# A change to a kernel

A Trainium2 kernel in raw Bass. Each change is traced through the code before it is run; then its result is given, and at the end why.

## The inputs

From the reference program:

~~~python
kernel_name = 'mk_xattn_ffn_d2_seqx_r4_8c0225'
~~~

The reference program's inputs, by name, type and shape:

~~~text
x: float32 [8, 256, 512]
ctx_512: float32 [8, 256, 128]
L0_xattn_Wq: float32 [512, 512]
L0_xattn_Wkv_expand: float32 [1024, 128]
L0_xattn_Wout: float32 [512, 512]
L0_ffn_W1: float32 [2048, 512]
L0_ffn_W2: float32 [512, 2048]
L1_xattn_Wq: float32 [2048, 512]
L1_xattn_w_kc_q: float32 [16, 128, 384]
L1_xattn_w_kc_kv: float32 [16, 128, 128]
L1_xattn_W_qr: float32 [16, 384, 64]
L1_xattn_W_kr: float32 [16, 128, 64]
L1_xattn_Wo: float32 [512, 2048]
L1_ffn_router_w: float32 [8, 512]
L1_ffn_down_w: float32 [8, 16, 512]
L1_ffn_up_w: float32 [8, 512, 16]
~~~

## The kernel

This version passes the check below. Parts that the changes do not touch are left out, as marked.

~~~python
from contextlib import ExitStack
import concourse.bass as bass
from concourse import mybir
F32 = mybir.dt.float32
# ... lines 5 to 10 stand in the diff
P = 128
B, S, D = 8, 256, 512
TPB = S // P
TILES = B * TPB
DC = D // P
CTX = 128
DMA = 16
EPS = 1e-5
H0, HD0 = 16, 32
GROUPS = H0 // 4
F = 2048
FC = F // P
MAGIC = 1.5 * 2.0 ** 23
H1, R1 = 16, 64
PAIRS = H1 // 2
E, EI = 8, 16
G = E * EI
def products(pe, out, pairs, start=True, stop=True):
    last = None
    for n, (lh, ll, rh, rl) in enumerate(pairs):
        pe.matmul(out, ll, rh, start=start and n == 0, stop=False)
        pe.matmul(out, lh, rl, start=False, stop=False)
        last = pe.matmul(out, lh, rh, start=False, stop=stop and n == len(pairs) - 1)
    return last
def f32(ap):
    return ap.bitcast(F32)
class Memory:
    def __init__(self, nc, phase):
        self.nc, self.phase, self.stack = nc, phase, ExitStack()
    def __enter__(self):
        self.stack.__enter__()
        return self
    def __exit__(self, *a):
        return self.stack.__exit__(*a)
    def sb(self, name, shape, dt=F32):
        return self.stack.enter_context(self.nc.sbuf_tensor(f"{self.phase}_{name}", shape, dt))
    def ps(self, name, shape, dt=F32):
        return self.stack.enter_context(self.nc.psum_tensor(f"{self.phase}_{name}", shape, dt))
    def sem(self, name):
        return self.stack.enter_context(self.nc.semaphore(f"{self.phase}_{name}"))
    def block(self):
        return self.nc.Block()
class Store:
    UNIT = 4 * 1024
    def __init__(self, nc, memory, units):
        self.nc, self.offset = nc, -(-nc.sbuf_base // 32) * 32
        memory.sb("store", [P, units * self.UNIT // 4])
    def place(self, name, start, shape, dt=F32):
        return self.nc.alloc_sbuf_tensor_at(name, shape, dt, offset=self.offset + start * self.UNIT)[:]
def tile_stats(dve, x_tile, stats, mean_var):
    dve.bn_stats(stats, x_tile)
    dve.drain()
    return dve.bn_aggr(mean_var, stats)
def inverse_deviations(nc, phase, mv, rstd, loads=(), scale=1.0):
    with Memory(nc, phase) as m:
# ... lines 66 to 69 left out
        with m.block() as block:
            @block.sync
            def _(sp):
                for dst, src, arrived in loads:
                    sp.dma_start(dst, src).then_inc(arrived, DMA)
# ... lines 75 to 88 left out
            def _(act):
                act.wait_ge(var_ready, 1)
                act.activation(dev[:, :], var[:, :], ACT.Sqrt).then_inc(dev_ready, 1)
CH = 4
ACT_POS, DVE_POS = 4, 8
SUM_ACT, SUM_DVE, SIGN_AT = (4, 17), (10, 36), (9, 23)
def quantise_at(i, j):
    return 20 + j if i == 0 else 47 + j if j < 2 else 48 + j
def pool_deviations(pool, mv, rstd, var, sq, power, tiles, scale=1.0):
    pool.tensor_scalar(var[:, :], mv[:, tiles, 1], EPS, None, ALU.add)
    pool.drain()
    pool.tensor_tensor(rstd[:, tiles], var[:, :], power[:, :], ALU.pow)
    pool.drain()
    pool.tensor_tensor(sq[:, :], rstd[:, tiles], rstd[:, tiles], ALU.mult)
    pool.drain()
    pool.tensor_tensor(sq[:, :], sq[:, :], var[:, :], ALU.mult)
    pool.drain()
    pool.tensor_scalar(sq[:, :], sq[:, :], -0.5 * scale, 1.5 * scale, ALU.mult, ALU.add)
    pool.drain()
    pool.tensor_tensor(rstd[:, tiles], rstd[:, tiles], sq[:, :], ALU.mult)
    return pool.drain()
STEPS0 = [["S0", "lnt0+", "pv2'", "T3'", "proj0"],
          ["S1", "pv3'", "proj1", "out0'", "T0"],
          ["S2", "v0", "out1'", "pv0", "proj2", "T1"],
          ["S3", "lnt1+", "v1", "pv1", "proj3", "T2"]]
BEGIN0 = ["lnt0", "lnt1", "proj0", "proj1"]
FIRST0 = [["S0", "proj2'", "proj3'", "lnt0~", "lnt1~", "v0'", "v1'"],
          ["S1", "proj0", "proj1", "T0"],
          ["S2", "v0", "pv0", "proj2", "T1"],
          ["S3", "lnt0+", "lnt1+", "v1", "pv1", "proj3", "T2"]]
END0 = ["pv2'", "T3'", "pv3'", "xt0", "out0'", "out1'"]
MEANS0 = {(2, 1): ["S1", "pv3'", "proj1", "out0'", "mean0", "T0"], (5, 2): ["S2", "v0", "out1'", "pv0", "mean1", "proj2", "T1"]}
BANKS0 = 4
def steps_of_layer0():
    for x in BEGIN0:
        yield x.rstrip("0123"), 0, int(x[-1])
    for b in range(B + 1):
        slots = [END0] if b == B else FIRST0 if b == 0 else STEPS0
        for n, slot in enumerate(slots):
            for x in MEANS0.get((b, n), slot):
                kind, i = x.rstrip("'~+0123"), int(x.strip("'~+")[-1])
                own = b + (1 if kind in ("proj", "v") or "~" in x else 0) + (2 if "+" in x else 0) - (1 if "'" in x else 0)
                if kind == "xt":
                    own = 0
                if not 0 <= own < B:
                    continue
                if kind == "mean":
                    own = 0
                for part in (("TY", "TZ", "TX") if kind == "T" else (kind,)):
                    yield part, own, i
def layer0_attention(nc, io, X, mv, rstd, ident, identb, store, w1, w2, w_mean, early):
    SCALE = float(HD0) ** -0.5
    with Memory(nc, "a") as m:
# ... lines 142 to 156 stand in the diff
        w_raw = [store.place(f"w{i + 1}_raw", 0, [P, CH * F]) for i in range(2)]
        w_src = (io["w1"].rearrange("(c p) n -> p c n", p=P), io["w2"].rearrange("(k c p) n -> k p c n", p=P, k=CH))
        w_in = [[m.sem(f"w{i + 1}_in{k}") for k in range(CH)] for i in range(2)]
        ones, part, total, limit = (m.sb("ones", [P, P]), m.sb("part", [P, 2, 12]), m.sb("total", [P, 2]), m.sb("limit", [P, 2]))
        thrown = store.place("w_thrown", 25, [P, 2 * D], BF16)
        ones_ready, act_summed, w_summed, crossed, limit_ready, signed, quantised, restated = (
            m.sem(n) for n in ("ones_ready", "act_summed", "w_summed", "crossed", "limit_ready", "signed", "quantised", "restated"))
        def quantised_part(i, start, width):
            k, at = start // F, start % F
            flat = w1[:, k, :] if i == 0 else w2[k].rearrange("p c n -> p (c n)")
            return flat[:, at:at + width]
        y = store.place("y0", 26, [P, TPB, D])
        early_xq, early_xqT, early_s1 = early
        early_yr = store.place("early_yr", 27, [P, D])
        early_amax, early_unit, early_scale = (m.sb(n, [P, TPB]) for n in ("early_amax", "early_unit", "early_scale"))
        early_y_ready, early_quant, early_turned = m.sem("early_y_ready"), m.sem("early_quant"), m.sem("early_turned")
        yT_h = m.sb("yT_h0", [P, DC, S], F32R)[:], store.place("a_yT_h1", 19, [P, DC, S], F32R)
        yT_l = m.sb("yT_l0", [P, DC, S], F32R)[:], store.place("a_yT_l1", 20, [P, DC, S], F32R)
        ctx_raw = [m.sb(f"ctx_raw{i}", [P, S]) for i in range(2)]
        cT_h = [m.sb(f"cT_h{i}", [P, S], F32R) for i in range(2)]
        cT_l = [m.sb(f"cT_l{i}", [P, S], F32R) for i in range(2)]
        qk_h, qk_l = m.sb("qk_h", [P, 2, GROUPS, S], F32R), m.sb("qk_l", [P, 2, GROUPS, S], F32R)
        V = [store.place(f"V0_{i}", at, [P, TPB, D]) for i, at in enumerate((27, 18))]
        neg_max, sums, inv = (m.sb(n, [P, 2, 2, 2]) for n in ("neg_max", "sums", "inv"))
        probs = [m.sb(f"probs{i}", [P, 4, 3 * P]) for i in range(2)]
        pT = m.sb("pT", [P, 4, 3 * P])
        c_h, c_l = m.sb("c_h", [P, 4, S], F32R), m.sb("c_l", [P, 4, S], F32R)
        stats = m.sb("stats", [P, TPB, 6])
        s = m.ps("s", [P, 4, D])
        work = [m.ps(f"work{i}", [P, D]) for i in range(BANKS0)]
        ctx_in, ctx_hi, ctx_lo = m.sem("ctx_in"), m.sem("ctx_hi"), m.sem("ctx_lo")
        y_ready, y_turned, y_hi, y_lo = (m.sem(n) for n in ("y_ready", "y_turned", "y_hi", "y_lo"))
        projected, proj_hi, proj_lo = m.sem("projected"), m.sem("proj_hi"), m.sem("proj_lo")
        valued, v_moved = m.sem("valued"), m.sem("v_moved")
        scored, maxed, exped, inverted, normed = (m.sem(n) for n in ("scored", "maxed", "exped", "inverted", "normed"))
        p_turned, k0_copied, k1_copied = m.sem("p_turned"), m.sem("k0_copied"), m.sem("k1_copied")
        weighted, c_hi, c_lo = m.sem("weighted"), m.sem("c_hi"), m.sem("c_lo")
        put_out, added = m.sem("put_out"), m.sem("added")
        steps = [step for step in steps_of_layer0()]
        pieces = [step for step in steps if step[0] != "S"]
        bank_of = {piece: n % BANKS0 for n, piece in enumerate(pieces)}
        held_by = {piece: pieces[n - BANKS0] for n, piece in enumerate(pieces) if n >= BANKS0}
        with m.block() as block:
            @block.sync
            def _(sp):
                x_tiles = io["x"].rearrange("(t p) d -> p t d", p=P)
                wq, wo = (io[name].rearrange("(c p) n -> p c n", p=P) for name in ("wq0", "wo0"))
                def load_x(i):
                    tiles = slice(*loads[i])
                    sp.dma_start(X[:, tiles, :], x_tiles[:, tiles, :]).then_inc(x_in[i], DMA)
                def load_context(b):
                    if b >= 2:
                        sp.wait_ge(ctx_lo, b - 1)
                    sp.dma_start(ctx_raw[b % 2][:, :], io["ctxT"][:, b * S:(b + 1) * S]).then_inc(ctx_in, DMA)
                def load_w2(k):
                    sp.wait_ge(quantised, 4 * (k + 1))
                    sp.dma_start(w_raw[1][:, k * F:(k + 1) * F].rearrange("p (c n) -> p c n", c=FC // CH), w_src[1][k]
                                 ).then_inc(w_in[1][k], DMA)
                load_x(0)
                load_x(1)
                sp.dma_start(ident[:, :], io["ident"]).then_inc(ident_in, DMA)
                for c in range(DC):
                    sp.dma_start(wq_raw[:, c, :], wq[:, c, :]).then_inc(wq_in[c], DMA)
                load_context(0)
# ... lines 221 to 227 stand in the diff
                for i in range(3, len(loads)):
                    load_x(i)
                sp.dma_start(wo_raw, wo).then_inc(wo_in, DMA)
                sp.wait_ge(ctx_in, 2 * DMA)
                load_context(2)
                sp.wait_ge(ctx_in, 3 * DMA)
                load_context(3)
# ... lines 235 to 241 stand in the diff
                for b in range(4, B):
                    sp.wait_ge(ctx_in, b * DMA)
                    load_context(b)
                    if b >= B - 2:
                        load_w2(b - (B - 2))
                load_w2(2)
                load_w2(3)
            @block.tensor
            def _(pe):
                def take_bank(piece):
                    if piece in held_by:
                        kind, b, i = held_by[piece]
                        slot = b * 4 + i
                        if kind == "lnt":
                            pe.wait_ge(y_lo, b * TPB + i + 1)
                        elif kind == "proj":
                            pe.wait_ge(proj_lo, slot + 1)
                        elif kind == "v":
                            pe.wait_ge(v_moved, b * TPB + i + 1)
                        elif kind == "pv":
                            pe.wait_ge(c_lo, slot + 1)
                        elif kind == "out":
                            pe.wait_ge(added, b * TPB + i + 1)
                        elif kind == "mean":
                            pe.wait_ge(limit_ready, i + 1)
                        elif kind == "TX":
                            pe.wait_ge(k1_copied, slot + 1)
                        else:
                            pe.wait_ge(k0_copied, 2 * slot + (1 if kind == "TY" else 2))
                    return work[bank_of[piece]]
                def scores(b, i):
# ... lines 273 to 279 stand in the diff
                        out, tok, keys = slice(t * P, t * P + width), slice(t * P, (t + 1) * P), slice(0, width)
                        for n, (q, k) in enumerate(((qk_l, qk_h), (qk_h, qk_l), (qk_h, qk_h))):
                            for h in range(4):
# ... lines 283 to 291 stand in the diff
                        pe.wait_ge(ident_in, DMA)
                        pe.wait_ge(y0_ready, 1)
                    else:
                        pe.wait_ge(y_ready, (b - 1) * TPB + i + 1)
                    for c in range(DC):
                        last = pe.transpose(out[:, c * P:(c + 1) * P], y[:, i, c * P:(c + 1) * P], ident[:, :])
                    last.then_inc(y_turned, 1)
                def project(b, i, out):
                    h, l, ch, cl = yT_h[b % 2], yT_l[b % 2], cT_h[b % 2], cT_l[b % 2]
                    if i == 0:
                        pe.wait_ge(y_lo, (b + 1) * TPB)
                        if b == 0:
                            pe.wait_ge(wq_lo, DC)
                    cols = slice(i * P, (i + 1) * P)
                    products(pe, out[:, 0:S], [(wq_h[:, c, cols], wq_l[:, c, cols], h[:, c, :], l[:, c, :])
                                               for c in range(DC)])
                    if i == 0:
                        pe.wait_ge(ctx_lo, b + 1)
                        if b == 0:
                            pe.wait_ge(k_lo, 1)
                    products(pe, out[:, S:2 * S], [(wkv_h[:, cols], wkv_l[:, cols], ch[:, :], cl[:, :])]).then_inc(projected, 1)
                def values(b, i, out):
                    pe.wait_ge(ctx_lo, b + 1)
                    if b == 0 and i == 0:
                        pe.wait_ge(v_lo, 1)
                    tok = slice(i * P, (i + 1) * P)
                    products(pe, out[:, :], [(cT_h[b % 2][:, tok], cT_l[b % 2][:, tok], wkv_h[:, D:2 * D], wkv_l[:, D:2 * D])]
                             ).then_inc(valued, 1)
                def turn_probs(kind, b, i, out):
                    slot = b * 4 + i
                    pe.wait_ge(normed, 2 * slot + (1 if kind == "TY" else 2))
                    if kind == "TX":
                        for h in range(4):
                            last = pe.transpose(out[:, h * P:(h + 1) * P], probs[i % 2][:, h, 2 * P:3 * P], ident[:, :])
                    else:
                        for j in range(2):
                            h = j + (2 if kind == "TZ" else 0)
                            for t in range(2):
                                last = pe.transpose(out[:, (2 * j + t) * P:(2 * j + t + 1) * P],
                                                    probs[i % 2][:, h, t * P:(t + 1) * P], ident[:, :])
                    last.then_inc(p_turned, 1)
                def weigh_values(b, i, out):
                    slot = b * 4 + i
                    if i == 0:
                        pe.wait_ge(v_moved, (b + 1) * TPB)
                    pe.wait_ge(k0_copied, 2 * slot + 2)
                    for h in range(4):
                        head, rows = slice((4 * i + h) * HD0, (4 * i + h + 1) * HD0), slice(32 * h, 32 * h + 32)
                        pe.matmul(out[rows, 0:S], V[b % 2][:, 0, head], pT[:, h, 0:S], start=True, stop=False,
                                  tile_position=(0, 32 * h))
                    pe.wait_ge(k1_copied, slot + 1)
                    for h in range(4):
                        head, rows = slice((4 * i + h) * HD0, (4 * i + h + 1) * HD0), slice(32 * h, 32 * h + 32)
                        last = pe.matmul(out[rows, P:S], V[b % 2][:, 1, head], pT[:, h, S:S + P], start=False, stop=True,
                                         tile_position=(0, 32 * h))
                    last.then_inc(weighted, 1)
                def project_out(b, i, out):
# ... lines 349 to 352 left out
                    tok = slice(i * P, (i + 1) * P)
                    products(pe, out[:, :], [(c_h[:, j, tok], c_l[:, j, tok], wo_h[:, j, :], wo_l[:, j, :])
# ... lines 355 to 359 left out
                def turn_early_tokens(out):
                    pe.wait_ge(early_quant, 1)
                    for c in range(DC):
                        last = pe.transpose(out[:, 0:D // 2].bitcast(BF16)[:, c * P:(c + 1) * P], early_xq[0][:, c * P:(c + 1) * P],
                                            identb[:, :])
# ... lines 365 to 387 left out
            def _(act):
# ... lines 389 to 412 left out
                def exponentials(b, i, pair, q):
# ... lines 414 to 418 left out
                    at = slice(q * P, (2 * q + 1) * P)
# ... lines 420 to 464 left out
                for i in range(2):
                    half = slice(i * D, (i + 1) * D)
                    act.wait_ge(wkv_in[i], DMA)
                    act.activation(wkv_h[:, half], wkv_raw[:, half], ACT.Copy).then_inc(wkv_hi, 1)
# ... lines 469 to 512 left out
                    weights_at(b, 2)
                    split_proj(b + 1, 2)
                    copy_probs(b, 1)
                    weights_at(b, 3)
                    if b == 0:
                        split_y(2, 0)
                    split_y(b + 2, 1)
                    exponentials(b, 3, 0, 0)
                    split_c(b, 1)
                    exponentials(b, 3, 0, 1)
                    exponentials(b, 3, 1, 0)
                    exponentials(b, 3, 1, 1)
                    split_proj(b + 1, 3)
                copy_probs(B - 1, 2)
                split_c(B - 1, 2)
                copy_probs(B - 1, 3)
                split_c(B - 1, 3)
                act.wait_ge(early_turned, 1)
                act.activation(early_xqT.rearrange("p c t -> p (c t)"),
                               work[bank_of["xt", 0, 0]][:, 0:D // 2].bitcast(BF16), ACT.Copy)
            @block.gpsimd
            def _(pool):
                def normalise_y(b, i):
                    if not b < B:
                        return
                    pool.wait_ge(y_turned, (b - 1) * TPB + i + 1)
                    tile = b * TPB + i
                    pool.tensor_scalar(y[:, i, :], X[:, tile, :], mv[:, tile, 0:1], rstd[:, tile:tile + 1],
                                       ALU.subtract, ALU.mult).then_inc(y_ready, 1)
                def normalise(b, i):
                    for pair in range(2):
                        pool.wait_ge(inverted, 2 * (b * 4 + i) + pair + 1)
                        for q in range(2):
                            p = probs[i % 2][:, 2 * pair:2 * pair + 2, q * P:(2 * q + 1) * P]
                            last = pool.tensor_tensor(p, p, inv[:, pair, q, :].unsqueeze(2).broadcast_to([P, 2, (q + 1) * P]),
                                                      ALU.mult)
                        last.then_inc(normed, 1)
                def split_wo(c):
                    pool.wait_ge(wo_hi, c + 1)
                    pool.tensor_tensor(wo_l[:, c, :], wo_raw[:, c, :], f32(wo_h[:, c, :]), ALU.subtract).then_inc(wo_lo, 1)
                def deviations(b):
                    pool.wait_ge(measured, b + 1)
                    return pool_deviations(pool, mv, rstd, var, sq, power, slice(b * TPB, b * TPB + TPB), SCALE)
                def early_tokens():
                    pool.wait_ge(y_turned, TILES)
                    for i in range(TPB):
                        pool.tensor_scalar(y[:, i, :], X[:, i, :], mv[:, i, 0:1], rstd[:, i:i + 1], ALU.subtract, ALU.mult
                                           ).then_inc(early_y_ready, 1)
                def feed_forward_deviations(b):
                    pool.wait_ge(restated, b + 1)
                    pool_deviations(pool, mv, rstd, var, sq, power, slice(b * TPB, b * TPB + TPB))
                pool.memset(power[:, :], -0.5)
                pool.memset(ones[:, :], 1.0).then_inc(ones_ready, 1)
# ... lines 566 to 575 stand in the diff
                normalise_y(1, 0)
                normalise_y(1, 1)
                for b in range(B):
                    normalise(b, 0)
                    if b == 0:
                        deviations(2)
                        normalise_y(2, 0)
                        normalise_y(2, 1)
                    normalise(b, 1)
                    if b == 0:
                        for c in range(DC):
                            split_wo(c)
                    if b + 3 < B:
                        deviations(b + 3)
                    if b > 0:
                        normalise_y(b + 3, 0)
                    normalise(b, 2)
                    if b > 0:
                        normalise_y(b + 3, 1)
                    if b == B - 1:
                        early_tokens()
                    normalise(b, 3)
                    if b == 0:
                        normalise_y(3, 0)
                        normalise_y(3, 1)
                    else:
                        feed_forward_deviations(b - 1)
            @block.vector
            def _(dve):
                def split_context(b):
                    if not b < B:
                        return
                    dve.wait_ge(ctx_hi, b + 1)
                    dve.tensor_tensor(cT_l[b % 2][:, :], ctx_raw[b % 2][:, :], f32(cT_h[b % 2][:, :]), ALU.subtract).then_inc(ctx_lo, 1)
                def split_y(b, i):
                    if not b < B:
                        return
                    dve.wait_ge(y_hi, b * TPB + i + 1)
                    tok, out = slice(i * P, (i + 1) * P), work[bank_of["lnt", b, i]]
                    dve.tensor_tensor(yT_l[b % 2][:, :, tok], out[:, :].rearrange("p (c t) -> p c t", c=DC),
                                      f32(yT_h[b % 2][:, :, tok]), ALU.subtract).then_inc(y_lo, 1)
                def split_proj(b, i):
                    if not 0 <= b < B:
                        return
                    dve.wait_ge(proj_hi, b * 4 + i + 1)
                    out = work[bank_of["proj", b, i]]
                    dve.tensor_tensor(qk_l[:, :, i, :], out[:, :].rearrange("p (a t) -> p a t", a=2), f32(qk_h[:, :, i, :]),
                                      ALU.subtract).then_inc(proj_lo, 1)
                def maxima(b, i, pair):
                    if pair == 0:
                        dve.wait_ge(scored, b * 4 + i + 1)
                    for q in range(2):
                        last = dve.tensor_reduce(neg_max[:, pair, q, :], s[:, 2 * pair:2 * pair + 2, q * P:(2 * q + 1) * P],
# ... lines 629 to 724 left out
                dve.tensor_tensor(wkv_l[:, 0:D], wkv_raw[:, 0:D], f32(wkv_h[:, 0:D]), ALU.subtract).then_inc(k_lo, 1)
# ... lines 726 to 810 left out
                def quantise_early_tokens(i):
                    one = slice(i, i + 1)
# ... lines 813 to 832 left out
def layer0_feed_forward(nc, io, X, mv, rstd, identb, w1, w2, mean, early, ahead, ahead_in):
    with Memory(nc, "b") as m:
# ... lines 835 to 863 left out
        with m.block() as block:
            @block.sync
            def _(sp):
                wq, kcq, wqr, kckv = ahead
                sp.dma_start(kcq, io["kcq"].rearrange("h (c p) k -> p h c k", p=P)).then_inc(ahead_in, DMA)
                sp.dma_start(wqr, io["wqr"].rearrange("h (c p) r -> p h c r", p=P)).then_inc(ahead_in, DMA)
                sp.dma_start(wq, io["wq1"].rearrange("(h k) d -> k h d", k=P)).then_inc(ahead_in, DMA)
                sp.dma_start(kckv, io["kckv"].rearrange("h k d -> k h d")).then_inc(ahead_in, DMA)
            @block.tensor
            def _(pe):
                def step(t, par):
                    if has(t, 0):
                        pe.wait_ge(h_quant, t + 1)
                        after(pe, h_copied, 2 * t)
                        for c in range(FC):
                            last = pe.transpose(hT[:, c, :], hq[:, c * P:(c + 1) * P], identb[:, :])
# ... lines 880 to 901 left out
                    if has(t, 3):
# ... lines 903 to 905 left out
                        for c in range(DC):
                            last = pe.transpose(xT[:, c, :], rounded[:, c * P:(c + 1) * P], identb[:, :])
# ... lines 908 to 910 left out
            def _(act):
                def step(t, par):
# ... lines 913 to 922 left out
                    if has(t, 2):
                        for n in range(2):
                            act.wait_ge(upped, 2 * t + n + 5)
                            cols = slice(n * F // 2, (n + 1) * F // 2)
# ... lines 927 to 933 left out
            def _(pool):
                pool.memset(power[:, :], -0.5)
                for t in range(EARLY, TILES):
                    if t == TILES // 2:
                        pool.wait_ge(remeasured, 1)
                        pool_deviations(pool, mv, rstd, var, sq, power, slice(TILES - TPB, TILES))
# ... lines 940 to 1001 left out
def score_weights(nc, A_h, A_l, ahead, ahead_in, ident, loads, kr, kr_h, kr_l, kr_in, tokens_and_context):
    with Memory(nc, "cw") as w:
# ... lines 1004 to 1013 left out
        with w.block() as block:
            @block.sync
            def _(sp):
                for dst, src, arrived in loads[0]:
                    sp.dma_start(dst, src).then_inc(arrived, DMA)
                sp.wait_ge(midT_made, 2)
                for dst, src, arrived in loads[1]:
                    sp.dma_start(dst, src).then_inc(arrived, DMA)
# ... lines 1022 to 1025 left out
            def _(pe):
                pe.wait_ge(ahead_in, 4 * DMA)
                for p in range(PAIRS):
                    out = banks[p // PB][:, p % PB * P:(p % PB + 1) * P]
                    for c in range(3):
                        for i in range(2):
                            last = pe.matmul(out[i * R1:(i + 1) * R1, :], wqr[:, 2 * p + i, c, :], kcq[:, 2 * p + i, c, :],
                                             start=c == 0, stop=c == 2, tile_position=(0, i * R1))
                    if p % PB == PB - 1:
                        last.then_inc(midT_made, 1)
                for g in range(2):
                    pe.wait_ge(midT_moved, g + 1)
                    for p in range(g * PB, (g + 1) * PB):
                        last = pe.transpose(turned[g][:, p % PB * P:(p % PB + 1) * P], midT[:, p, :], ident[:, :])
                    last.then_inc(mid_made, 1)
                def turn_weight(n):
# ... lines 1042 to 1045 left out
                    for p in range(g * PB, (g + 1) * PB):
                        last = pe.transpose(turned[n % 4][:, p % PB * P:(p % PB + 1) * P], AT[:, p, c * P:(c + 1) * P],
                                            ident[:, :])
                    last.then_inc(A_made, 1)
                for p in range(PAIRS):
# ... lines 1051 to 1053 left out
                    for i in range(2):
                        last = pe.matmul(banks[2 + p % 2][i * R1:(i + 1) * R1, :], mid[:, 2 * p + i, :], wq[:, 2 * p + i, :],
                                         start=True, stop=True, tile_position=(0, i * R1))
# ... lines 1057 to 1085 left out
            def _(dve):
                for n in range(2 * DC):
                    cols = slice(n // DC * D, (n // DC + 1) * D)
# ... lines 1089 to 1093 left out
def layer1_attention(nc, io, X, mv, rstd, ident, store, ahead, ahead_in, expert_raw, expert_in, first):
    with Memory(nc, "c") as m:
        A_h, A_l = (store.place(name, at, [P, DC, H1 * R1], F32R) for name, at in (("A_h", 21), ("A_l", 0)))
        VO_h, VO_l = (store.place(name, at, [P, H1, D], F32R) for name, at in (("VO_h", 4), ("VO_l", 12)))
        wo, wo_in = store.place("wo1", 12, [P, H1, D]), m.sem("wo_in")
# ... lines 1099 to 1118 left out
        def tokens_and_context(pool):
            pool.memset(all_power[:, :], -0.5)
            pool.drain()
            pool_deviations(pool, mv, rstd, all_var, all_sq, all_power, slice(0, TILES))
# ... lines 1123 to 1127 left out
        first_context = io["ctx1"][0:1, :, :, :].rearrange("b p a s -> p (b a) s")
        score_weights(nc, A_h, A_l, ahead, ahead_in, ident,
                      (((table[:], io["table"], table_in), (ctx_raw[:], first_context, ctx_in), (kr[:], io["kr"], kr_in)),
                       ((wo, io["wo1"].rearrange("(h k) n -> k h n", k=P), wo_in),)),
# ... lines 1132 to 1134 left out
        own = (slice(0, R1), slice(R1, P))
        neg_max, sums, inv = m.sb("neg_max", [P, 4]), m.sb("sums", [P, 4]), m.sb("inv", [P, 4])
        probs = [store.place(f"probs1_{i}", at, [P, 4, S]) for i, at in enumerate((20, 25))]
        pT_h, pT_l = m.sb("pT_h", [P, 2, 2 * S], F32R), m.sb("pT_l", [P, 2, 2 * S], F32R)
        c_h, c_l = (store.place(name, at, [P, 2 * S], F32R) for name, at in (("c1_h", 26), ("c1_l", 27)))
# ... lines 1140 to 1162 left out
        def b_no(b, slot, what, last=False):
# ... lines 1164 to 1171 left out
        with m.block() as block:
            @block.sync
            def _(sp):
                for dst, name in zip(expert_raw, ("wd", "wu", "iota")):
                    src = io[name].rearrange("(c p) n -> p c n", p=P) if name == "wd" else io[name]
                    sp.dma_start(dst[:], src).then_inc(expert_in, DMA)
                for b in range(1, B):
                    sp.wait_ge(kv_ready, b)
                    sp.dma_start(ctx_raw[:], io["ctx1"][b:b + 1, :, :, :].rearrange("b p a s -> p (b a) s")
                                 ).then_inc(ctx_in, DMA)
            @block.gpsimd
            def _(pool):
# ... lines 1184 to 1187 left out
                def deviations(b):
                    pool.wait_ge(measured, b + 1)
                    pool_deviations(pool, mv, rstd, var, sq, all_power[:, 0:TPB], slice(b * TPB, b * TPB + TPB))
# ... lines 1191 to 1204 left out
                for i, cols in enumerate((slice(0, G + E), slice(G + E, S))):
# ... lines 1206 to 1211 left out
            def _(pe):
                def transpose_y(b, t):
                    bank, made = ((bank_a, a_made), (bank_b, b_made))[t]
                    pe.wait_ge(y_ready, b * TPB + t + 1)
                    for c in range(DC):
                        last = pe.transpose(bank[:, c * P:(c + 1) * P], y[:, t, c * P:(c + 1) * P], ident[:, :])
                    last.then_inc(made, 1)
                def project(par, p, n):
                    pe.wait_ge(a_free, n)
                    cols = slice(p * P, (p + 1) * P)
# ... lines 1222 to 1225 left out
                def scores(b, p, n_proj):
# ... lines 1227 to 1229 left out
                    k = slice(S, 2 * S)
                    for t in range(TPB):
                        q = slice(t * P, (t + 1) * P)
# ... lines 1233 to 1237 left out
                def transpose_probs(s, p):
                    pe.wait_ge(normed, s + 1)
                    for k in range(2):
# ... lines 1241 to 1244 left out
                        for hq in range(4):
                            last = pe.transpose(turn[k][:, hq * P:(hq + 1) * P], probs[p % 2][:, hq, k * P:(k + 1) * P], ident[:, :])
                        last.then_inc(turned, 1)
                def attend(s, par, n):
                    pe.wait_ge(b_free, n)
                    for k in range(2):
                        pe.wait_ge(turn_lo, 2 * s + k + 1)
                        kv = slice(k * P, (k + 1) * P)
# ... lines 1253 to 1314 left out
                for t in range(TPB):
                    for c in range(DC):
                        last = pe.transpose(score[t][:].rearrange("p a s -> p (a s)")[:, c * P:(c + 1) * P],
                                            first_y[0][:, t, c * P:(c + 1) * P], ident[:, :])
# ... lines 1319 to 1391 left out
            def _(dve):
# ... lines 1393 to 1397 left out
                def split_y(t, n):
                    bank, hi, free = ((bank_a, a_hi, a_free), (bank_b, b_hi, b_free))[t]
                    dve.wait_ge(hi, n + 1)
                    cols = slice(t * P, (t + 1) * P)
# ... lines 1402 to 1480 left out
def layer1_experts(nc, out_dram, X, mv, rstd, ident, iota, first):
    GE, WIDTH = G + E, 256
    UP = 3
    with Memory(nc, "d") as m:
# ... lines 1485 to 1491 left out
        chosen, mask = m.sb("chosen", [P, TPB, 2, E]), two("mask", [P, TPB, E])
# ... lines 1493 to 1510 left out
        with m.block() as block:
            @block.sync
            def _(sp):
                dst = out_dram.rearrange("(t p) d -> p t d", p=P)
                for tile in range(TILES):
                    sp.wait_ge(added, tile + 1)
                    sp.dma_start(dst[:, tile, :], X[:, tile, :]).then_inc(stored, DMA)
                sp.wait_ge(stored, TILES * DMA)
            @block.tensor
            def _(pe):
# ... lines 1521 to 1528 left out
                def expert_out(b):
                    pe.wait_ge(g_lo, b + 1)
                    for t in range(TPB):
                        tile, tok = b * TPB + t, slice(t * P, (t + 1) * P)
                        if tile >= UP:
                            pe.wait_ge(added, tile - UP + 1)
                        products(pe, up[tile % UP][:, :], [(g_h[b % 2][:, tok], g_l[b % 2][:, tok], wu_h[:, :], wu_l[:, :])]
                                 ).then_inc(upped, 1)
                def turn_gated(b):
# ... lines 1538 to 1540 left out
                    for t in range(TPB):
                        last = pe.transpose(turn_g[:, t * P:(t + 1) * P], act_h[b % 2][:, t, :], ident[:, :])
                    last.then_inc(g_turned, 1)
                def turn_y(b):
# ... lines 1545 to 1547 left out
                    for t in range(TPB):
                        for c in range(DC):
                            last = pe.transpose(turn[:, t, c, :], y[b % 2][:, t, c * P:(c + 1) * P], ident[:, :])
# ... lines 1551 to 1593 left out
            def _(pool):
# ... lines 1595 to 1598 left out
                def apply_gates(b):
# ... lines 1600 to 1602 left out
                    gates = gate[b % 2][:].rearrange("p t e -> p (t e)").unsqueeze(2).broadcast_to([P, TPB * E, EI])
                    pool.tensor_tensor(units, units, gates, ALU.mult).then_inc(g_ready, 1)
                pool.memset(power[:, :], -0.5)
                for s in steps:
# ... lines 1607 to 1610 left out
                    if s == 0:
                        pool.wait_ge(measured, 1)
                        pool_deviations(pool, mv, rstd, var, sq, power, slice(TILES - TPB, TILES))
            @block.vector
            def _(dve):
                def choose(b):
# ... lines 1617 to 1630 left out
                    dve.tensor_tensor(chosen[:], iota[:, :].unsqueeze(1).unsqueeze(1).broadcast_to([P, TPB, 2, E]),
                                      index_f[:].unsqueeze(3).broadcast_to([P, TPB, 2, E]), ALU.is_equal)
                    dve.drain()
                    dve.tensor_tensor(mask[b % 2][:], chosen[:, :, 0, :], chosen[:, :, 1, :], ALU.add)
                def gates(b):
# ... lines 1636 to 1639 left out
                    dve.tensor_tensor(gate[b % 2][:], mask[b % 2][:], w[:], ALU.mult)
                    dve.drain()
                    dve.tensor_tensor(gate[b % 2][:], gate[b % 2][:], total[:, :].unsqueeze(2).broadcast_to([P, TPB, E]),
# ... lines 1643 to 1659 left out
                        for tile in range((s - 1) * TPB, s * TPB):
                            dve.wait_ge(upped, tile + 1)
                            dve.tensor_tensor(X[:, tile, :], X[:, tile, :], up[tile % UP][:, :], ALU.add).then_inc(added, 1)
                    if 0 <= s < B:
                        dve.wait_ge(g_hi, s + 1)
                        dve.tensor_tensor(g_l[s % 2][:, :], turn_g[:, 0:TPB * P], f32(g_h[s % 2][:, :]), ALU.subtract
                                          ).then_inc(g_lo, 1)
def program(nc, io, out):
    with Memory(nc, "g") as g:
        X = g.sb("x", [P, TILES, D])
        mv = g.sb("mean_var", [P, TILES, 2])
        rstd = g.sb("rstd", [P, TILES])
        ident = g.sb("ident", [P, P])
        identb = g.sb("identb", [P, P], BF16)
        store = Store(nc, g, 28)
        w1 = store.place("w1", 21, [P, DC, F], BF16)
        w2 = [store.place(f"w2_{k}", at, [P, FC // CH, D], BF16) for k, at in enumerate((25, 0, 1, 2))]
        w_mean = g.sb("w_mean", [P, 2])
        ahead = (store.place("wq1", 4, [P, H1, D]), store.place("kcq", 12, [P, H1, 3, P]),
                 store.place("wqr", 18, [P, H1, 3, R1]), store.place("kckv", 26, [P, H1, CTX]))
        ahead_in = g.sem("ahead_in")
        early = ([store.place(f"early_xq{i}", 3, [P, 3, D], BF16)[:, i, :] for i in range(TPB)],
                 store.place("early_xqT", 3, [P, 3, DC, P], BF16)[:, 2, :, :], g.sb("early_s1", [P, TPB]))
        expert_raw = (g.sb("wd", [P, DC, G + E]), g.sb("wu", [P, D]), g.sb("iota", [P, E]))
        expert_in = g.sem("expert_in")
        layer0_attention(nc, io, X, mv, rstd, ident, identb, store, w1, w2, w_mean, early)
        layer0_feed_forward(nc, io, X, mv, rstd, identb, w1, w2, w_mean, early, ahead, ahead_in)
        first = ([store.place(f"d_y{i}", 21 + i, [P, TPB, D]) for i in range(2)],
                 store.place("d_yT_h0", 1, [P, TPB, DC, P], F32R), store.place("d_yT_l0", 2, [P, TPB, DC, P], F32R),
                 store.place("d_wd_h", 23, [P, DC, S], F32R), store.place("d_wd_l", 24, [P, DC, S], F32R),
                 store.place("d_wu_h", 0, [P, D], F32R), store.place("d_wu_l", 3, [P, D], F32R))
        layer1_attention(nc, io, X, mv, rstd, ident, store, ahead, ahead_in, expert_raw, expert_in, first)
        layer1_experts(nc, out, X, mv, rstd, ident, expert_raw[2], first)
def arrays(x, ctx_512, L0_xattn_Wq, L0_xattn_Wkv_expand, L0_xattn_Wout, L0_ffn_W1, L0_ffn_W2, L1_xattn_Wq, L1_xattn_w_kc_q,
           L1_xattn_w_kc_kv, L1_xattn_W_qr, L1_xattn_W_kr, L1_xattn_Wo, L1_ffn_router_w, L1_ffn_down_w, L1_ffn_up_w):
    import numpy as np
    c = np.ascontiguousarray
    x, ctx = np.asarray(x), np.asarray(ctx_512)
    def tokens(a):
        return a.reshape(TPB, P, CTX).transpose(1, 0, 2).reshape(P, S)
    swapped = np.concatenate([ctx[..., CTX // 2:], ctx[..., :CTX // 2]], -1)
    ctx1 = np.stack([np.stack([tokens(ctx[b]), ctx[b].T, tokens(swapped[b]), swapped[b].T], 1) for b in range(B)])
    inv_freq = np.float32(1.0) / np.float32(10000.0) ** (np.arange(0, CTX, 2, dtype=np.float32) / np.float32(CTX))
    freqs = np.arange(S, dtype=np.float32)[:, None] * inv_freq[None, :]
    sin, cos = np.repeat(np.sin(freqs), 2, axis=-1), np.repeat(np.cos(freqs), 2, axis=-1)
    sin = sin * np.where(np.arange(CTX) < CTX // 2, -1, 1).astype(np.float32)
    table = np.stack([tokens(cos), cos.T, tokens(sin), sin.T], 1).astype(np.float32)
    causal = np.arange(P)[None, :] <= np.arange(P)[:, None]
    return {
        "x": c(x.reshape(B * S, D)),
        "ctxT": c(ctx.reshape(B * S, CTX).T),
        "wq0": c(np.asarray(L0_xattn_Wq).T),
# ... lines 1712 to 1718 stand in the diff
        "wqr": c(L1_xattn_W_qr),
        "wq1": c(L1_xattn_Wq),
        "kckv": c(L1_xattn_w_kc_kv),
        "wo1": c(np.asarray(L1_xattn_Wo).T),
        "kr": c(np.asarray(L1_xattn_W_kr).transpose(1, 0, 2).reshape(CTX, H1 * R1)),
        "table": c(table),
        "ctx1": c(ctx1),
        "wd": c(np.concatenate([np.asarray(L1_ffn_down_w).reshape(E * EI, D).T, np.asarray(L1_ffn_router_w).T], 1)),
        "wu": c(np.asarray(L1_ffn_up_w).transpose(0, 2, 1).reshape(E * EI, D)),
        "iota": np.tile(np.arange(E, dtype=np.float32), (P, 1)),
    }
def kernel(**inputs):
    import concourse.bacc as bacc
    import numpy as np
    from concourse.bass_utils import run_bass_kernel_spmd
    nc = bacc.Bacc("TRN2", target_bir_lowering=False, num_devices=1)
    placed = arrays(**inputs)
    io = {n: nc.dram_tensor(f"in_{n}", a.shape, mybir.dt.from_np(a.dtype), kind="ExternalInput").ap()
          for n, a in placed.items()}
    out = nc.dram_tensor("out", (B * S, D), F32, kind="ExternalOutput").ap()
    program(nc, io, out)
    r = run_bass_kernel_spmd(nc, [{f"in_{n}": a for n, a in placed.items()}], core_ids=[0])
    return np.asarray(r.results[0]["out"]).reshape(B, S, D)
~~~

## The check

Each version is built for the chip and then run in the instruction-level simulator with its race detector on. The run must end, and the outputs must be finite and agree with the reference within bounds. A version can fail by a data race, a semaphore race, a deadlock, NaN or inf, wrong values, a read of memory that it has not written, or a refusal by the build. The simulator fills memory that was never written with NaN and refuses most reads of bytes that still belong to an earlier tile. The race detector takes semaphore waits and drains, with what follows from them, as order. Queue order serves between TensorE's matmuls and transposes, except in the row-tile case below; on another engine it does not order a compute instruction's write after an earlier compute instruction's read, whatever the distance. It also counts as data races, when nothing orders them, two engines on one PSUM bank and 32-partition quadrant, reads included; two matmuls from different row tiles of one tiling mode into one bank and quadrant; and two Pool instructions in which different Q7 cores both read or both write the same 16 partitions, the cores being counted from each operand's start partition. A wait on an engine's compute instruction covers its earlier compute instructions. Most reads of SBUF or PSUM bytes last written under another tensor's name are refused, padding included.

## Change 1, to the kernel above

~~~diff
--- before.py
+++ after.py
@@ -5,6 +5,7 @@
 F32R = mybir.dt.float32r
 BF16 = mybir.dt.bfloat16
 U32 = mybir.dt.uint32
+U16 = mybir.dt.uint16
 ALU = mybir.AluOpType
 ACT = mybir.ActivationFunctionType
 AX = mybir.AxisListType
@@ -142,15 +143,15 @@
         wq_h, wq_l, wo_h, wo_l = (store.place(name, at, [P, DC, D], F32R)
                                   for name, at in (("wq0_h", 8), ("wq0_l", 10), ("wo0_h", 14), ("wo0_l", 16)))
         wkv_h, wkv_l = store.place("wkv0_h", 12, [P, 2 * D], F32R), store.place("wkv0_l", 13, [P, 2 * D], F32R)
-        maskb = m.sb("maskb", [P, P], BF16)
+        mask = m.sb("mask", [P, 4, P], BF16)
         wq_raw, wo_raw = (store.place(name, at, [P, DC, D]) for name, at in (("wq0_raw", 0), ("wo0_raw", 3)))
-        wkv_raw, maskf = store.place("wkv0_raw", 2, [P, 2 * D]), store.place("mask_raw", 5, [P, P])
+        wkv_raw = store.place("wkv0_raw", 2, [P, 2 * D])
         var, sq, power = m.sb("var", [P, TPB]), m.sb("sq", [P, TPB]), m.sb("power", [P, TPB])
         first_stats = m.sb("first_stats", [P, TILES, 6])
         loads = [(0, 1), (1, 2)] + [(TPB * b, TPB * b + TPB) for b in range(1, B)]
         x_in, wq_in = [m.sem(f"x_in{i}") for i in range(len(loads))], [m.sem(f"wq_in{c}") for c in range(DC)]
         wkv_in, wo_in = [m.sem(f"wkv_in{i}") for i in range(2)], m.sem("wo_in")
-        ident_in, mask_in, masked = m.sem("ident_in"), m.sem("mask_in"), m.sem("masked")
+        ident_in, mask_in, identb_made = m.sem("ident_in"), m.sem("mask_in"), m.sem("identb_made")
         wq_hi, wq_lo, wkv_hi, k_lo, v_lo, wo_hi, wo_lo = (
             m.sem(n) for n in ("wq_hi", "wq_lo", "wkv_hi", "k_lo", "v_lo", "wo_hi", "wo_lo"))
         measured, rstd0_ready, y0_ready = m.sem("measured"), m.sem("rstd0_ready"), m.sem("y0_ready")
@@ -221,7 +222,7 @@
                 for i in range(2):
                     half = slice(i * D, (i + 1) * D)
                     sp.dma_start(wkv_raw[:, half], io["wkv0"][:, half]).then_inc(wkv_in[i], DMA)
-                sp.dma_start(maskf, io["mask"]).then_inc(mask_in, DMA)
+                sp.dma_start(mask[:].bitcast(U16), io["mask"].rearrange("p (q k) -> p q k", q=4)).then_inc(mask_in, DMA)
                 load_x(2)
                 sp.wait_ge(ctx_in, DMA)
                 load_context(1)
@@ -235,7 +236,7 @@
                 sp.wait_ge(wq_lo, DC)
                 sp.wait_ge(k_lo, 1)
                 sp.wait_ge(v_lo, 1)
-                sp.wait_ge(masked, 1)
+                sp.wait_ge(mask_in, DMA)
                 sp.wait_ge(wo_lo, DC)
                 for k in range(CH):
                     sp.dma_start(w_raw[0][:, k * F:(k + 1) * F], w_src[0][:, k, :]).then_inc(w_in[0][k], DMA)
@@ -273,7 +274,8 @@
                     slot = b * 4 + i
                     pe.wait_ge(proj_lo, slot + 1)
                     if slot == 0:
-                        pe.wait_ge(masked, 1)
+                        pe.wait_ge(identb_made, 1)
+                        pe.wait_ge(mask_in, DMA)
                     if slot > 0:
                         pe.wait_ge(exped, 2 * slot)
                     for t, width in enumerate((P, S)):
@@ -283,9 +285,12 @@
                                 rows = slice(32 * h, 32 * h + 32)
                                 pe.matmul(s[:, h, out], q[rows, 0, i, tok], k[rows, 1, i, keys], start=t == 0 and n == 0,
                                           stop=False, tile_position=(32 * h, 0))
-                    for h in range(4):
-                        pe.matmul(s[:, h, 0:P], identb[:, :], maskb[:, :], start=False, stop=False)
-                        last = pe.matmul(s[:, h, 2 * P:3 * P], identb[:, :], maskb[:, :], start=False, stop=True)
+                    for q in range(4):
+                        for h in range(4):
+                            rows, tok = slice(32 * h, 32 * h + 32), slice(32 * q, 32 * q + 32)
+                            last = pe.matmul(s[tok, h, 0:4 * P].rearrange("p (t k) -> p t k", t=2)[:, :, 0:P], identb[rows, rows],
+                                             mask[rows, q, :].unsqueeze(1).broadcast_to([32, 2, P]), start=False, stop=True,
+                                             tile_position=(32 * h, 32 * q))
                     last.then_inc(scored, 1)
                 def turn_y(b, i, out):
                     if b == 0:
@@ -566,10 +571,7 @@
                 deviations(0).then_inc(rstd0_ready, 1)
                 pool.wait_ge(y0_ready, 1)
                 pool.wait_ge(ident_in, DMA)
-                pool.tensor_copy(identb[:, :], ident[:, :])
-                pool.wait_ge(mask_in, DMA)
-                pool.tensor_copy(maskb[:, :], maskf)
-                pool.drain().then_inc(masked, 1)
+                pool.tensor_copy(identb[:, :], ident[:, :]).then_inc(identb_made, 1)
                 pool.wait_ge(wkv_hi, 2)
                 pool.tensor_tensor(wkv_l[:, D:2 * D], wkv_raw[:, D:2 * D], f32(wkv_h[:, D:2 * D]), ALU.subtract).then_inc(v_lo, 1)
                 deviations(1)
@@ -1712,7 +1714,7 @@
         "wkv0": c(np.asarray(L0_xattn_Wkv_expand).T),
         "wo0": c(np.asarray(L0_xattn_Wout).T),
         "ident": np.eye(P, dtype=np.float32),
-        "mask": np.where(causal, 0.0, -2.0 ** 127).astype(np.float32),
+        "mask": np.tile(np.where(causal, 0, 0xFF00).astype(np.uint16).reshape(4, 32, P).transpose(1, 0, 2).reshape(32, 4 * P), (4, 1)),
         "w1": c(np.asarray(L0_ffn_W1).T),
         "w2": c(np.asarray(L0_ffn_W2).T),
         "kcq": c(np.asarray(L1_xattn_w_kc_q).transpose(0, 2, 1)),
~~~

### Trace

1. Hunks in order.
 - `U16` is added.
 - `maskb` [P, P] BF16 becomes `mask` [P, 4, P] BF16. `maskf` (store unit 5) goes, and semaphore `masked` is replaced by `identb_made`.
 - The SP queue loads `mask` directly, viewed as U16.
 - SP's wait before the `w_raw[0]` loads becomes `mask_in`.
 - PE's first `scores` waits on `identb_made` and `mask_in`.
 - The eight full-array mask matmuls become sixteen 32x32-tile matmuls into `s`.
 - Pool loses the mask copy, a wait and a drain.
 - The host array "mask" becomes uint16 [128, 512].

2. Host values. `np.where(causal, 0, 0xFF00)` has shape [128, 128]. `reshape(4, 32, P)` gives [q, m, k], `transpose(1, 0, 2)` gives [m, q, k], then [32, 512], and `np.tile(..., (4, 1))` gives [128, 512]. Row 32h+m, column q*128+k therefore holds causal[32q+m, k]. As bf16, 0xFF00 is sign 1, exponent 11111110 = 254, mantissa 0, which is -2^127, the old value. Sample: h=2, m=5, q=3 gives token 101, masked for k > 101. Correct.

3. The load. `mask[:].bitcast(U16)` is [128, 4, 128] and the source `rearrange("p (q k) -> p q k", q=4)` is [128, 4, 128]. Both sides are uint16, so there is no cast on a hardware-generated DMA, and rows are contiguous. All 65,536 elements are written under the name of `mask`, which is fresh space from `m.sb`. No unwritten byte remains to be read after `mask_in` reaches 16.

4. What the mask matmul computes. Stationary is `identb[rows, rows]` with rows 32h..32h+31, a 32x32 identity block on the diagonal. Moving is `mask[rows, q, :].unsqueeze(1).broadcast_to([32, 2, P])`, 256 columns with a repeated source. Output m is partition 32q+m and receives mask[32h+m, q, k] = causal bias of token 32q+m.
 Output columns: `0:4*P` split as t=2, k=256, then `[:, :, 0:P]`, gives 0..127 and 256..383. The scores loop writes t=0 to 0..127 and t=1 to 128..383, where keys 128..255 of the second token tile land in 256..383. These are the same column sets as the old `0:P` and `2 * P:3 * P`. The shapes agree at 2x128 on both sides.

5. Operand legality. Both inputs start at partition 32h, matching row position 32h; output starts at 32q, matching column position 32q. Both inputs are bf16, with K=32, M=32 and N=256, and the output stays inside the one 2 KiB bank of `s[:, h]`. The Trainium skill's TensorE page describes exactly this combination of row and column tiles as composing. Start partition 96 is already in use for rows in `scores` and for columns in `weigh_values`.

6. Do different row tiles meet in one bank? `s` is [P, 4, 512] fp32, one bank per h. Scores for h use `tile_position=(32 * h, 0)` into bank h, and mask matmuls for h use row 32h into bank h. First trips: (q=0,h=0) bank 0 quadrant 0 row tile 0; (0,1) bank 1 quadrant 0 row tile 32. Middle: (2,1) bank 1 quadrant 2 row tile 32. Last: (3,3) bank 3 quadrant 3 row tile 96. Every bank sees one row tile only. So neither the row-tile conflict nor an unordered pair across row tiles arises; within a row tile TensorE order serves.

7. Accumulate bits. The start matmul is t=0, n=0 for each h, writing columns 0..127 on all 128 partitions. By the PSUM page it clears bank h over all four quadrants and sets those columns; t=1 then overwrites and sets 128..383 with its first matmul. Mask matmuls carry `start=False`, so they add where the bits are set, in every quadrant. No later start in the slot clears them.

8. Does `scored` cover all sixteen? The increment sits on (3,3), the last issued. The check counts a wait on an engine's compute instruction as covering its earlier compute instructions, and the TensorE page has matmuls end in program order even across tiles. `maxima` waits `scored >= b * 4 + i + 1`; one increment per slot is kept. The next slot's overwrite still waits `exped >= 2 * slot`. No new reader or writer of `s` appears.

9. Readiness of `identb`. Pool: `pool.tensor_copy(identb[:, :], ident[:, :]).then_inc(identb_made, 1)`, an increment on the producing instruction. PE waits 1 at slot 0, and the later `turn_early_tokens` is on the same queue after that wait. Layer 0's feed-forward use follows the block end. Could it stall? Pool's copy needs `y0_ready` and `ident_in`, unchanged; `mask_in` needs only a DMA issued before SP's first wait on it. No cycle.

10. Pool neighbours with the drain removed. Before the copy, `pool_deviations` ends in `return pool.drain()`. After it comes the `wkv_l` subtraction, touching neither `ident` nor `identb`, then `deviations(1)`, which writes `var` and `sq`; their last reads in `deviations(0)` precede that call's final drain. `power` was written before several drains. All operands start at partition 0, so each core keeps its own partitions. The lost drain ordered nothing else.

11. SP's wait before `w_raw[0]`, units 0 to 7. The bytes under it were `wq_raw` 0-1, `wkv_raw` 2, `wo_raw` 3-4 and the old mask at 5. Unit 5 now has no earlier user in the printed code. The rest are closed by `wq_lo`, `k_lo`, `v_lo` and `wo_lo`. The `mask_in` wait there is merely redundant.

12. Space: `mask` grows by 768 bytes per partition, with 32-byte rounding assumed.
 Global: 32768 + 128 + 64 + 512 + 256 + store 114688 + 32 + 32 + 2176 + 2048 + 32 = 152736.
 Phase a: mask 1024, var/sq/power 96, first_stats 384, ones 512, part 96, total/limit 64, early trio 96, yT pair 8192, ctx_raw and cT 6144, qk pair 16384, three small 96, probs 12288, pT 6144, c pair 8192, stats 64 = 59776.
 Together 212512, against 208 KiB = 212992 from the SBUF page. That leaves 480 bytes, less whatever small base the builder reserves. It fits, though narrowly; the old total was 211744.

13. Names. `q`, `rows` and `tok` are rebound after the score loops finish. `maskb`, `maskf` and `masked` have no printed use left. `causal` is still read.

14. Weighing. No fault was found. The riskiest new access is the 32x32 mask matmul into `s`, closed by `tile_position=(32 * h, 32 * q)` together with `s[tok, h, ...]`, which binds each bank to one row tile. The remaining doubt is the 480-byte space margin and the builder's acceptance of the small tiles. The forecast is a pass.

Verdict before the run: it passes the check (chance of passing: 88 in 100).

### Result

The version passed the check. It also gave the right result on a Trainium2 chip.

## Why change 1 passed

A near version failed with a data race:

~~~text
RaceCondition: Single-core race (core 0)
READ(g_identb) without proper synchronization with prior op WRITE(g_identb) which is Pool instruction #14, but this READ is only synchronized with Pool instructions through #13.
Prior Instruction I-4104 :  PL TensorCopy wait:S[a_ident_in]>=16 out=[dt.bfloat16@g_identb_set:[[128, 128], [1, 128]]] in=[dt.float32@g_ident_set:[[128, 128], [1, 128]]] 
Current Instruction I-212 :  PE Matmult out=[dt.float32@a_s_set:[[2048, 32], [256, 2], [1, 128]]] in=[dt.bfloat16@a_mask_set:[[512, 32], [0, 2], [1, 128]], dt.bfloat16@g_identb_set:[[128, 32], [1, 32]]] start_tensor_calc=False stop_tensor_calc=True tile_size=(32, 32) tile_position=(0, 0) 
~~~

From that version to this one:

~~~diff
--- before.py
+++ after.py
@@ -152,5 +152,5 @@
         x_in, wq_in = [m.sem(f"x_in{i}") for i in range(len(loads))], [m.sem(f"wq_in{c}") for c in range(DC)]
         wkv_in, wo_in = [m.sem(f"wkv_in{i}") for i in range(2)], m.sem("wo_in")
-        ident_in, mask_in = m.sem("ident_in"), m.sem("mask_in")
+        ident_in, mask_in, identb_made = m.sem("ident_in"), m.sem("mask_in"), m.sem("identb_made")
         wq_hi, wq_lo, wkv_hi, k_lo, v_lo, wo_hi, wo_lo = (
             m.sem(n) for n in ("wq_hi", "wq_lo", "wkv_hi", "k_lo", "v_lo", "wo_hi", "wo_lo"))
@@ -275,4 +275,5 @@
                     pe.wait_ge(proj_lo, slot + 1)
                     if slot == 0:
+                        pe.wait_ge(identb_made, 1)
                         pe.wait_ge(mask_in, DMA)
                     if slot > 0:
@@ -571,5 +572,5 @@
                 pool.wait_ge(y0_ready, 1)
                 pool.wait_ge(ident_in, DMA)
-                pool.tensor_copy(identb[:, :], ident[:, :])
+                pool.tensor_copy(identb[:, :], ident[:, :]).then_inc(identb_made, 1)
                 pool.wait_ge(wkv_hi, 2)
                 pool.tensor_tensor(wkv_l[:, D:2 * D], wkv_raw[:, D:2 * D], f32(wkv_h[:, D:2 * D]), ALU.subtract).then_inc(v_lo, 1)
~~~

The easiest place to break is `identb`: Pool writes it and TensorE reads it at slot 0. Before the change, `pool.drain().then_inc(masked, 1)` followed both Pool copies and PE waited on `masked`. The change deletes that pair, and PE's `mask_in` wait replaces only its mask half.

The rule, given in the Trainium skill's architecture page, is that engines synchronize only through semaphores; the check's text counts semaphore waits and drains, with what follows from them, as order. Here `pool.tensor_copy(identb[:, :], ident[:, :]).then_inc(identb_made, 1)` with `pe.wait_ge(identb_made, 1)` supplies the edge.

The near version has the copy but lacks this increment, this wait and the semaphore they use. Its message names the pair: I-4104, the Pool TensorCopy into `g_identb` (Pool instruction #14), and I-212, the PE Matmult reading it, synchronized only through #13. PE's remaining waits at slot 0 do not reach the copy. PE waits on `v_lo`, which would cover it, only in `values`, and `FIRST0` puts "S0" before "v0'".

The tiled matmuls hold because head h stays in bank h and row tile 32h, while q selects the output quadrant.

The trace in hindsight. Step 9 decided it: it ties the Pool copy's own increment to PE's wait at slot 0, the edge whose absence raced in the near version. Step 10 correctly clears the rest of the removed drain, and steps 6 and 7 the banks and accumulate bits. The recount gives 152736 + 59776 = 212512 bytes against about 208 KiB, with 211744 before the change.

Step 12 assumed 32-byte rounding and left the builder's reserved base open; the build accepted the space and the 32x32 tiles, which settles both doubts in step 14. The chip's right result supports the new operand forms there too.

To carry over. When a change removes a semaphore that stood behind two copies and moves one copy to a DMA, check that the other copy is still ordered before its first read: by a block end, or by an increment, on itself, on a later compute instruction of its engine or on a drain behind it, that its reader waits on directly or through another engine's wait.
